# A change to a kernel

A Trainium2 kernel in raw Bass. Each change is traced through the code before it is run; then its result is given, and at the end why.

## The inputs

From the reference program:

~~~python
kernel_name = 'mk_macaron_d1_jaxref_r8_83ef56'
~~~

The reference program's inputs, by name, type and shape:

~~~text
L0_attn_x: float32 [8, 512, 128]
L0_attn_wq: float32 [128, 128]
L0_attn_bq: float32 [128]
L0_attn_wk: float32 [128, 128]
L0_attn_bk: float32 [128]
L0_attn_wv: float32 [128, 128]
L0_attn_bv: float32 [128]
L0_attn_wo: float32 [128, 128]
L0_attn_bo: float32 [128]
L0_attn_gamma: float32 [128]
L0_attn_beta: float32 [128]
L0_ffn_router_w: float32 [64, 128]
L0_ffn_w_gate: float32 [64, 128, 96]
L0_ffn_w_up: float32 [64, 128, 96]
L0_ffn_w_down: float32 [64, 96, 128]
L0_ffn_ws_gate_up: float32 [128, 192]
L0_ffn_ws_down: float32 [96, 128]
~~~

## The kernel

This version passes the check below. Parts that the changes do not touch are left out, as marked.

~~~python
from contextlib import ExitStack
import concourse.bass as bass
from concourse import mybir
F32 = mybir.dt.float32
BF16 = mybir.dt.bfloat16
U32 = mybir.dt.uint32
I32 = mybir.dt.int32
ALU = mybir.AluOpType
ACT = mybir.ActivationFunctionType
X = mybir.AxisListType.X
P = 128
def macaron_kernel(nc, x_in, wq, bq, wk, bk, wv, bv, wo, bo, gamma, beta,
                   router_w, w_gate, w_up, w_down, ws_gate_up, ws_down, out):
    B, S, D = x_in.shape
    T = B * S
    NT = T // P
    E, _, F = w_gate.shape
    K8, C = 8, 64
    NP2 = E // 2
    GT = 4
    NG = NT // GT
    NQ = E // 4
    XW = D + E
    H, HD = 16, 8
    HS = S // H
    NH = P // HS
    NPART = 3
    LR = NPART * (NPART + 1) // 2 * HD
    CR = P // 2
    ER = CR + LR
    MR = ER + HD
    BT = 4
    NB = T // BT
    HC = C // 2
    EG = P // HC
    NK = E // EG
    SCALE = float(HD) ** -0.5
    MINUS_ONES = -(1.0 + 0x3F80 * 2.0 ** -23 + 2.0 ** -8)
    LN_EPS = 1e-5
    NBUF = 4
    NPB = 8
    HEAD = 6
    AW = 19072
    assert NH * HS == P and C * 2 == P and T % (P * GT) == 0
    x_rows = x_in.rearrange("b s d -> (b s) d")
    out_rows = out.rearrange("b s d -> (b s) d")
    xw_dram = [nc.dram_tensor(f"dispatch_rows{p}", [T, XW], F32, kind="Internal").ap() for p in range(2)]
    parts_dram = nc.dram_tensor("qk_parts", [4, NH, 2 * NPART, P, HS], BF16, kind="Internal").ap()
    ctx_dram = nc.dram_tensor("ctx", [4, P, 512], F32, kind="Internal").ap()
    acc_dram = [nc.dram_tensor(f"sums{p}", [2 * T + 2 * P, D], F32, kind="Internal").ap() for p in range(2)]
    list_dram = [nc.dram_tensor(f"lists{p}", [2, E, HC], F32, kind="Internal").ap() for p in range(2)]
    with ExitStack() as ctx:
        def sb(name, shape, dt=F32):
            return ctx.enter_context(nc.sbuf_tensor(name, shape, dt))
        def sem(name):
            return ctx.enter_context(nc.semaphore(name))
        def wait(eng, s, value):
            if isinstance(s, Event):
                s, value = s.sem, value + s.base
            if isinstance(value, int) and value <= 0:
                return
            eng.wait_ge(s, value)
        def wait_each(eng, *waits):
            ready, taken = [], []
            for s, value in waits:
                if isinstance(s, Event):
                    s, value = s.sem, value + s.base
                if not isinstance(value, int):
                    count = eng.alloc_register()
                    eng.reg_mov(count, value)
                    taken.append(count)
                    value = count
                elif value <= 0:
                    continue
                ready.append((s, value))
            for s, value in ready:
                eng.wait_ge(s, value)
            for count in taken:
                eng.free_register(count)
        def wait_apart(eng, *waits):
            wait_each(eng, (s_cst, 1), *waits)
        x_sb = sb("x_sb", [P, NT, D])
        z_sb = sb("z_sb", [P, NT * D])
        xT_all = z_sb[:]
        wgu_sb = sb("wgu_sb", [P, E, 2 * F])
        wd_sb = sb("wd_sb", [F, E, D])
        wsgu_sb = sb("wsgu_sb", [P, 2 * F])
        wsd_sb = sb("wsd_sb", [F, D])
        rw_sb = sb("rw_sb", [E, D])
        rwT = sb("rwT", [P, E])
        ident = sb("ident", [P, P])
        identb = sb("identb", [P, P], BF16)
        weight_of = sb("weight_of", [P, P // BT], BF16)
        block_base = sb("block_base", [P, NB // 2])
        spare = sb("spare", [P, 2])
        count = [sb(f"count{i}", [P, 2]) for i in range(2)]
        first_of = sb("first_of", [P, 3 * P])
        group_of = sb("group_of", [P, 2, EG])
        picked = [sb(f"picked{i}", [P, 2, EG]) for i in range(2)]
        pick_r = [sb(f"pick{i}", [P, 2]) for i in range(2)]
        row_f = [sb(f"row_f{i}", [P, 4]) for i in range(2)]
        sidx = sb("sidx", [P, NP2], U32)
        sums_sb = sb("sums_sb", [P, 4 * D])
        sum_r = [sums_sb[:, i * 2 * D:(i + 1) * 2 * D] for i in range(2)]
        stats = sb("stats", [P, NT, 6])
        mv = sb("mv", [P, NT, 2])
        rstd = sb("rstd", [P, NT])
        power = sb("power", [P, NT])
        xn_sb = sb("xn_sb", [P, 2, GT, D])
        arena = sb("arena", [P, AW])
        used = [0]
        def carve(words, start=None):
            if start is not None:
                used[0] = start
            a = used[0]
            used[0] += words
            assert used[0] <= AW, used[0]
            return arena[:, a:a + words]
        d_r = [carve(GT * E) for _ in range(2)]
        e_r = [carve(GT * E) for _ in range(2)]
        top_r = [carve(GT * K8) for _ in range(2)]
        w_r = [carve(GT * E) for _ in range(2)]
        m_r = [carve(GT) for _ in range(2)]
        den_r = [carve(GT) for _ in range(2)]
        xT_r = [carve(GT * P) for _ in range(2)]
        gT = [carve(2 * P) for _ in range(2)]
        hT = [carve(2 * P) for _ in range(2)]
        sil = [carve(2 * F) for _ in range(2)]
        assert used[0] <= 2 * H * P
        lists = carve(2 * NT * E, 2 * H * P)
        key = lists[:, 0:NT * E // 2].bitcast(BF16)
        KT = lists[:, NT * E:NT * E + NB // 2]
        small = lists[0:E, NT * E + NB // 2:NT * E + NB // 2 + (3 + BT) * C]
        candidates = lists[0:E, NT * E + NB // 2 + (3 + BT) * C:NT * E + NB // 2 + (3 + 2 * BT) * C]
        block_top = small[:, 0:C]
        block_bits, block_key = [small[:, i * C:(i + 1) * C].bitcast(I32) for i in (1, 2)]
        block_bit = [small[:, (3 + b) * C:(4 + b) * C].bitcast(I32) for b in range(BT)]
        cand = carve(C)
        merged = carve(2 * C)
        slots = carve(C)
        kc = carve(NP2)
        tok_row = carve(NP2)
        gidx = carve(NP2).bitcast(U32)
        NGB = 16
        gat_at = used[0]
        gat_all = carve(NGB * XW)
        gat = [gat_all[:, k * XW:(k + 1) * XW] for k in range(NGB)]
        hid = [carve(2 * F) for _ in range(2)]
        y_r = [carve(2 * D) for _ in range(2)]
        same = [carve(3 * P) for _ in range(3)]
        shh = [carve(GT * P) for _ in range(2)]
        shu = [carve(GT * P) for _ in range(2)]
        QC = H * P
        q_st = [carve(QC // 2, 0 if i == 0 else None).bitcast(BF16) for i in range(NBUF)]
        k_st = [carve(QC // 2).bitcast(BF16) for i in range(NBUF)]
        p_r = [carve(H * HS) for _ in range(NPB)]
        v_all = carve(NBUF * NH * 4 * 32)
        v_r = [v_all[:, i * NH * 128:(i + 1) * NH * 128].rearrange("p (g k c) -> p g k c", g=NH, k=4) for i in range(NBUF)]
        list_row = lists
        shs = [xT_r[0], xT_r[1]]
        xn_r = [carve(P) for _ in range(2)]
        xTt_r = [carve(P) for _ in range(2)]
        qk_r = [carve(2 * P) for _ in range(2)]
        res_r = [carve(2 * P) for _ in range(2)]
        part_r = [carve(3 * P).bitcast(BF16) for _ in range(2)]
        ctx_r = [carve(H * HS) for _ in range(2)]
        num_r = [carve(P) for _ in range(2)]
        den2_r = [carve(P) for _ in range(2)]
        cT_r = [carve(P) for _ in range(2)]
        mx_r = [carve(NH * 4) for _ in range(2)]
        mhl_r = [carve(NH * 4).bitcast(BF16) for _ in range(2)]
        mT_r = [carve(P // 2).bitcast(BF16)[0:32, :] for _ in range(2)]
        PAIRS = ((0, 3, 0), (0, 2, 3 * HD), (0, 1, 5 * HD), (1, 3, 6 * HD), (2, 3, ER))
        def heads(stack, rows, g):
            return stack[rows, g * 512:(g + 1) * 512]
        wqk_raw = sb("wqk_raw", [P, 2 * D])
        wqk_sb = sb("wqk_sb", [P, 2 * D])
        wv_sb = sb("wv_sb", [P, D])
        wo_sb = sb("wo_sb", [P, D])
        bqk_sb = sb("bqk_sb", [P, 2])
        bv_sb = sb("bv_sb", [P, 32])
        bo_sb = sb("bo_sb", [P, D])
        gamma_sb = sb("gamma_sb", [P, D])
        beta_sb = sb("beta_sb", [P, D])
        statz = sb("statz", [P, NT, 6])
        mvz = sb("mvz", [P, NT, 2])
        rstdz = sb("rstdz", [P, NT])
        negm = sb("negm", [P, NT])
        psum = ctx.enter_context(nc.psum_tensor("psum", [P, 8 * 512], F32))
# ... lines 190 to 224 left out
            def __init__(self, name, p):
                self.sem, self.base = ffn_sems[name], p * totals[name]
# ... lines 227 to 300 left out
        def use(kind, t):
            if isinstance(t, int):
                return where[kind, t]
            return 5 * t + (where[kind, 10] - 50)
        def lap(n, r, ring, per):
            return n * (per // ring) + (per - r * (per // ring))
        block = ctx.enter_context(nc.Block())
        @block.sync
        def _(sp):
# ... lines 310 to 327 left out
            def expert_weights(c):
                w, t = ((w_gate, wgu_sb[:, :, 0:F]), (w_up, wgu_sb[:, :, F:2 * F]), (w_down, wd_sb))[c // 8]
                part = slice(c % 8 * E // 8, (c % 8 + 1) * E // 8)
                sp.dma_start(t[:, part, :], w.rearrange("e k n -> k e n")[:, part, :]).then_inc(s_wexp, 16)
            def store_weights(f, g, r):
                ts = f.tiles[g]
                wait(sp, f.w, g + 1)
                sp.dma_start(xw_dram[f.p].rearrange("(i p) c -> p i c", p=P)[:, ts.start:ts.stop, D:XW],
                             w_r[r].rearrange("p (i e) -> p i e", i=GT)[:, 0:len(ts), :]).then_inc(f.ws[r].sem, 16)
            def ffn(f):
                def store_w(g, r):
                    store_weights(f, g, r)
# ... lines 340 to 348 left out
                def store_base(g, r):
                    wait(sp, f.shx if g < NG - 3 else f.shl, g + 1 if g < NG - 3 else g - (NG - 3) + 1)
                    sp.dma_start(acc_dram[f.p][T:2 * T, :].rearrange("(i p) d -> p i d", p=P)[:, bass.ds(g * GT, GT), :],
                                 x_sb[:, bass.ds(g * GT, GT), :]).then_inc(f.base[r].sem, 16)
                def store_list(h):
                    wait(sp, f.lst, h + 1)
                    sp.dma_start(list_dram[f.p][h], slots[0:E, h * HC:(h + 1) * HC]).then_inc(f.lsd.sem, 16)
                def load_rows(c):
                    part = slice(c * 4 * P, (c + 1) * 4 * P)
                    sp.dma_start(list_row[:, part], list_dram[f.p].rearrange("(o h) e c -> o (h e c)", o=1)[:, part].to_broadcast([P, 4 * P]))\
                      .then_inc(f.lrow[c].sem, 16)
# ... lines 360 to 386 left out
            def attention():
                def max_rows(t, r):
                    sp.wait_ge(a_read, use("m", t) + 1)
                    sp.dma_start(q_st[r][MR:MR + 2, :], mT_r[r % 2]).then_inc(a_mrow[r], 16)
                def stack_store(t, r):
                    sp.wait_ge(a_parts, t + 1)
                    sp.dma_start(parts_dram[r].rearrange("g c p s -> p (g c) s"),
                                 part_r[r % 2].rearrange("p (c s) -> p c s", s=HS)).then_inc(a_pst, 16)
# ... lines 395 to 413 left out
                def stack_load(t, r):
                    wait_each(sp, (a_ST, 16 * (t - 3)), (a_pst, 16 * t + 16))
                    queries_load(t, r)
                    if isinstance(t, int) and t == 0:
                        return
                    keys_load(t, r)
                def ctx_store(t, r):
                    sp.wait_ge(a_cx, t + 1)
                    sp.dma_start(ctx_dram[r], ctx_r[r % 2]).then_inc(a_cst, 16)
                def ctx_load(t, r):
                    wait_each(sp, (a_use, use("o", t - 2) + 1 if not isinstance(t, int) or t >= 2 else 0),
                              (a_cst, 16 * t + 16))
                    for k, dst in enumerate((num_r, den2_r)):
                        src = ctx_dram[r].rearrange("(g x) c -> g (x c)", g=NH)[:, k * HD * 512:(k + 1) * HD * 512]
                        sp.dma_start(dst[r % 2].rearrange("p (g s) -> p g s", g=NH),
                                     src.rearrange("g (p s) -> p g s", s=HS)).then_inc(a_cd[r % 2], 16)
                sp.wait_ge(s_vini, 1)
                sp.wait_ge(s_kini, 1)
                def first_rest():
                    parts = parts_dram[0].rearrange("g c (d j) s -> (c d) g (j s)", d=HD)
                    for first, last, row in PAIRS[3:]:
                        n, src = (last - first) * HD, NPART * HD
                        sp.dma_start(q_st[0][row:row + n, :], parts[first * HD:last * HD]).then_inc(a_late, 16)
                        sp.dma_start(k_st[0][row:row + n, :], parts[src:src + n]).then_inc(a_late, 16)
# ... lines 438 to 446 left out
                def step(n, r, end=NT):
                    mid = not isinstance(n, int)
                    if mid or n + 3 < end:
                        stack_load(n + 3, (r + 3) % NBUF)
                    if mid or n >= 1:
                        ctx_store(n - 1, (r - 1) % NBUF)
                        ctx_load(n - 1, (r - 1) % NBUF)
                    if mid or n + 1 < end:
                        max_rows(n + 1, (r + 1) % NBUF)
                    if mid or n + 4 < end:
                        stack_store(n + 4, r)
                def store_tokens(g):
# ... lines 459 to 489 left out
        def _(pool):
# ... lines 491 to 526 left out
            def token_rstd(f, g):
                ts = f.tiles[g]
                tiles = slice(ts.start, ts.stop)
                wait(pool, f.aggr, ts.stop)
                pool.tensor_scalar(rstd[:, tiles], mv[:, tiles, 1], LN_EPS, None, ALU.add).then_inc(f.ve.sem, 1)
                wait(pool, f.ve, g + 1)
                pool.tensor_tensor(rstd[:, tiles], rstd[:, tiles], power[:, 0:len(ts)], ALU.pow).then_inc(f.rs.sem, 1)
# ... lines 534 to 546 left out
                def shared_mul(g, r):
                    wait(pool, f.shs, g + 1)
                    wait(pool, f.shc, g + 1)
                    wait(pool, f.sho, g - 1)
                    pool.tensor_tensor(shh[r][0:F, :], shs[r][0:F, :], shu[r][0:F, :], ALU.mult).then_inc(f.shh.sem, 1)
                def shared_add(g):
                    wait(pool, f.shy, g + 1)
                    xs = x_sb[:, g * GT:(g + 1) * GT, :]
                    pool.tensor_tensor(xs, xs, z_sb[:, g * GT * P:(g + 1) * GT * P].rearrange("p (i d) -> p i d", i=GT),
                                       ALU.add).then_inc(f.shx.sem, 1)
# ... lines 557 to 568 left out
                def gather(k):
                    wait(pool, f.gtp, (k - NGB) // 2 + 1 if k >= NGB else 0)
                    wait(pool, f.pk, (k - NGB) // 2 + 1 if k >= NGB else 0)
                    wait(pool, f.idx, 1 + k // NK)
                    pool.indirect_dma_start(out=gat[k % NGB], out_offset=None, in_=xw_dram[f.p],
                                            in_offset=bass.IndirectOffsetOnAxis(ap=gidx[:, k:k + 1], axis=0),
                                            ).then_inc(f.gat[k % NGB].sem, 16)
# ... lines 576 to 615 left out
            def clear_stacks():
                wait(pool, ffns[0].smc, NQ)
                pool.memset(v_all, 1.0).then_inc(s_vini, 1)
                pool.wait_ge(s_vini, 1)
            def center(t, r):
                if t == GT:
                    root(GT, NT)
                normal(t, r)
                residual(t, r)
            def root(first, last):
                nth = {1: 1, GT: 2, NT: 3}[last]
                pool.wait_ge(a_aggr, last)
                pool.tensor_scalar(rstd[:, first:last], mv[:, first:last, 1], LN_EPS, None, ALU.add).then_inc(a_ve, 1)
                pool.wait_ge(a_ve, nth)
                pool.tensor_tensor(rstd[:, first:last], rstd[:, first:last], power[:, first:last], ALU.pow).then_inc(a_rs, 1)
                pool.wait_ge(a_rs, nth)
            def normal(t, r):
                xt = x_sb[:, bass.ds(t, 1), :].rearrange("p a d -> p (a d)")
                wait(pool, a_use, use("x", t - 2) + 1 if not isinstance(t, int) or t >= 2 else 0)
                wait(pool, a_zb, t - 1)
                pool.tensor_tensor(xn_r[r % 2], xt, mv[:, bass.ds(t, 1), 0].to_broadcast([P, D]), ALU.subtract)\
# ... lines 637 to 640 left out
            def residual(t, r):
                xt = x_sb[:, bass.ds(t, 1), :].rearrange("p a d -> p (a d)")
                pool.wait_ge(a_xn, t + 1)
                pool.tensor_tensor(z_sb[:, bass.ds(t * P, P)], xn_r[r % 2], bo_sb[:], ALU.add).then_inc(a_zb, 1)
                pool.tensor_tensor(xt, xt, beta_sb[:], ALU.add).then_inc(a_xb, 1)
            def split(t, r):
# ... lines 647 to 649 left out
                waits = [(a_read, use("q", t) + 1)]
                if not isinstance(t, int) or t >= 2:
                    waits.append((a_pst, 16 * (t - 1)))
                if t == 2:
# ... lines 654 to 662 left out
            def attention():
# ... lines 664 to 670 left out
                def z_gamma(g):
                    ts = ffns[1].tiles[g]
                    z = z_sb[:, ts.start * P:ts.stop * P].rearrange("p (i d) -> p i d", d=P)
                    pool.wait_ge(a_zn, ts.stop)
                    pool.tensor_tensor(z, z, gamma_sb[:].unsqueeze(1).to_broadcast([P, len(ts), P]), ALU.mult).then_inc(a_fin1, 1)
                def context(t, r):
                    pool.wait_ge(a_rc, t + 1)
                    wait(pool, a_use, use("o", t - 2) + 1 if not isinstance(t, int) or t >= 2 else 0)
                    pool.tensor_tensor(cT_r[r % 2], num_r[r % 2], den2_r[r % 2], ALU.mult).then_inc(a_ct, 1)
                split(2, 2)
# ... lines 681 to 720 left out
        def _(dve):
            def variance(first, last, stat, aggr):
                for i in range(first, last):
                    wait(dve, stat, i + 1)
                    dve.bn_aggr(mv[:, i, :], stats[:, i, :]).then_inc(aggr.sem if isinstance(aggr, Event) else aggr, 1)
            def token_stats(f, g):
                for i in range(g * GT, (g + 1) * GT):
                    dve.bn_stats(stats[:, i, :], x_sb[:, i, :]).then_inc(f.stat.sem, 1)
                variance(g * GT, (g + 1) * GT, f.stat, f.aggr)
            def v_copy(t, r):
                dve.wait_ge(a_use, use("v", t) + 1)
                wait(dve, a_PV, 4 * (t - 3))
                b = bv_sb[:].rearrange("p (k c) -> p k c", k=4).unsqueeze(1).to_broadcast([P, NH, 4, HD])
                dve.tensor_tensor(v_r[r][:, :, :, 0:HD], bank[7][:, 0:P].rearrange("p (g k c) -> p g k c", g=NH, k=4),
                                  b, ALU.add).then_inc(a_read, 1)
# ... lines 736 to 747 left out
            def neg_mean(f, g):
                tiles = slice(f.tiles[g].start, f.tiles[g].stop)
                wait(dve, f.rs, g + 1)
                dve.scalar_tensor_tensor(out=negm[:, tiles], in0=mv[:, tiles, 0], scalar=-1.0, in1=rstd[:, tiles],
                                         op0=ALU.mult, op1=ALU.mult).then_inc(f.nb.sem, 1)
            def neg_max(f, g, r):
                n = len(f.tiles[g])
                lg = bank[2 + r][:, 0:n * E].rearrange("p (j e) -> p j e", j=n)
                wait(dve, f.lg, g + 1)
                wait(dve, f.ex, g - 1)
                dve.tensor_reduce(m_r[r][:, 0:n], lg, X, ALU.max, negate=True).then_inc(f.mx.sem, 1)
# ... lines 759 to 778 left out
            def ffn(f):
# ... lines 780 to 802 left out
                def link(ins):
                    step[0] += 1
                    ins.then_inc(f.rnd.sem, 1)
                    wait(dve, f.rnd, step[0])
                def top_list(dst, src, done=None, last=False):
                    for c in range(0, HC, 8):
# ... lines 809 to 811 left out
                        else:
                            link(dve.max(dst[:, c:c + 8], src))
                        if not (last and final):
                            if done and final:
                                wait(dve, done, 1)
                            link(dve.match_replace(src, dst[:, c:c + 8], src, 0.0))
                def top_blocks(h):
                    part = slice(h * HC, (h + 1) * HC)
                    top_list(cand[:, part], KT, last=h == 1)
                def merge_blocks(h):
                    part, first = slice(h * HC, (h + 1) * HC), 2 * h * HC
                    link(dve.tensor_copy(merged[0:E, first:first + HC], cand[0:E, part]))
                    link(dve.tensor_copy(merged[0:E, first + HC:first + 2 * HC], cand[E:2 * E, part]))
                    top_list(block_top[:, part], merged[0:E, 0:first + 2 * HC], last=h == 1)
# ... lines 826 to 841 left out
                def top_tokens(h):
                    top_list(slots[0:E, h * HC:(h + 1) * HC], candidates[:, 0:(h + 1) * BT * HC], f.lst, last=h == 1)
# ... lines 844 to 850 left out
                def shared_add(g):
                    wait(dve, f.shy, g + 1)
                    xs = x_sb[:, g * GT:(g + 1) * GT, :]
                    dve.tensor_tensor(xs, xs, z_sb[:, g * GT * P:(g + 1) * GT * P].rearrange("p (i d) -> p i d", i=GT),
                                      ALU.add).then_inc(f.shl.sem, 1)
# ... lines 856 to 904 left out
                def sum_copy(q):
                    r = q % 2
                    wait(dve, f.sm, q + 1)
                    wait(dve, f.sca, 16 * 2 * (q - 1))
                    dve.tensor_copy(sum_r[r], bank[6][:, 0:2 * D]).then_inc(f.smc.sem, 1)
# ... lines 910 to 924 left out
                        sum_copy(q)
                    if q + 2 < NQ:
                        match(q + 2)
                    if q:
                        sum_copy(q)
                    if q + 2 < NQ:
                        pick(q + 2)
                    if q == 0:
                        open_blocks(1)
                    if q == 1:
                        top_tokens(1)
                    if q == 2:
                        indices(1)
                assert step[0] == totals["list_step"], step[0]
                def next_stats(g, now=False):
                    dve.wait_ge(s_xl[g], 16)
                    for j in range(GT):
                        dve.bn_stats(stats[:, bass.ds(g * GT + j, 1), :].rearrange("p a c -> p (a c)"),
                                     x_sb[:, bass.ds(g * GT + j, 1), :].rearrange("p a d -> p (a d)")).then_inc(a_stat, 1)
                        if now:
                            variance(j, j + 1, a_stat, a_aggr)
                if f.p == 1:
                    return
                for i in range(NBUF):
                    dve.memset(k_st[i][3 * P // 4:P, :].bitcast(F32), MINUS_ONES).then_inc(s_kset, 1)
                    dve.memset(q_st[i][CR:ER, QC // 2:QC], 0.0).then_inc(s_kset, 1)
                dve.wait_ge(s_kset, 2 * NBUF)
                for i in range(NBUF):
                    ins = dve.memset(k_st[i][CR:ER, 0:QC // 2], 0.0)
                ins.then_inc(s_kini, 1)
                dve.wait_ge(s_watt, 16 * 13)
                for i in range(2):
                    dve.tensor_copy(wqk_sb[:, i * D:(i + 1) * D].rearrange("k (d j) -> k d j", d=HD),
                                    wqk_raw[:, i * D:(i + 1) * D].rearrange("k (j d) -> k d j", d=HD)).then_inc(s_wqk, 1)
                next_stats(0, True)
                next_stats(1)
                next_stats(2)
                dve.wait_ge(s_vini, 1)
                split(0, 0)
                v_copy(0, 0)
                next_stats(3)
                next_stats(4)
                split(1, 1)
                v_copy(1, 1)
                for g in range(5, NG):
                    next_stats(g)
            def attention():
                variance(GT, NT, a_stat, a_aggr)
                def row_max(t, r, p):
                    dve.wait_ge(a_S, 8 * t + (p + 1))
                    src = psum[:, (p % 2) * 1024:(p % 2) * 1024 + 1024].rearrange("p (a k) -> p a k", a=2)
                    dve.tensor_reduce(mx_r[r % 2][:, p:p + 9:8], src, X, ALU.max).then_inc(a_mx, 1)
                def max_high(t, r):
                    dve.wait_ge(a_mx, 8 * t + 8)
                    dve.tensor_copy(mhl_r[r % 2][:, 0:4 * NH], mx_r[r % 2]).then_inc(a_hi, 1)
                def max_low(t, r):
                    dve.wait_ge(a_hi, t + 1)
                    dve.tensor_tensor(mhl_r[r % 2][:, 4 * NH:8 * NH], mx_r[r % 2], mhl_r[r % 2][:, 0:4 * NH],
                                      ALU.subtract).then_inc(a_hl, 1)
                def ctx_div(t, r):
                    dve.wait_ge(a_cd[r % 2], lap(t, r % 2, 2, 16 * 2))
                    dve.reciprocal(den2_r[r % 2], den2_r[r % 2]).then_inc(a_rc, 1)
                    if t < NT - 2:
                        return
                    dve.wait_ge(a_rc, t + 1)
                    wait(dve, a_use, use("o", t - 2) + 1)
                    dve.tensor_tensor(cT_r[r % 2], num_r[r % 2], den2_r[r % 2], ALU.mult).then_inc(a_ctl, 1)
                def z_add(t):
                    dve.wait_ge(a_use, use("o", t) + 1)
                    dve.wait_ge(a_zb, t + 1)
                    z = z_sb[:, bass.ds(t * P, P)]
                    dve.tensor_tensor(z, bank[7][:, 0:P], z, ALU.add).then_inc(a_read, 1)
                def z_stats(t):
                    dve.wait_ge(a_read, use("o", t) + 1)
                    dve.bn_stats(statz[:, bass.ds(t, 1), :].rearrange("p a c -> p (a c)"),
                                 z_sb[:, bass.ds(t * P, P)]).then_inc(a_zs, 1)
                for p in range(8):
                    row_max(0, 0, p)
                    if p == 3:
                        v_copy(2, 2)
                max_high(0, 0)
                max_low(0, 0)
                for p in range(HEAD):
                    row_max(1, 1, p)
                def z_var(g):
                    for t in ffns[1].tiles[g]:
                        dve.wait_ge(a_zs, t + 1)
                        dve.bn_aggr(mvz[:, t, :], statz[:, t, :]).then_inc(a_za, 1)
                def z_neg_mean(g):
                    ts = ffns[1].tiles[g]
                    tiles = slice(ts.start, ts.stop)
                    dve.wait_ge(a_zrs, g + 1)
                    dve.scalar_tensor_tensor(out=negm[:, tiles], in0=mvz[:, tiles, 0], scalar=-1.0, in1=rstdz[:, tiles],
                                             op0=ALU.mult, op1=ALU.mult).then_inc(a_znm, 1)
                def x_add(g):
                    ts = ffns[1].tiles[g]
                    z = z_sb[:, ts.start * P:ts.stop * P].rearrange("p (i d) -> p i d", d=P)
                    xs = x_sb[:, ts.start:ts.stop, :]
                    dve.wait_ge(a_xb, ts.stop)
                    dve.wait_ge(a_fin1, g + 1)
                    dve.tensor_tensor(xs, xs, z, ALU.add).then_inc(a_fin, 1)
                def x_stats(g, first=0, last=GT):
                    dve.wait_ge(a_fin, g + 1)
                    for i in ffns[1].tiles[g][first:last]:
                        dve.bn_stats(stats[:, i, :], x_sb[:, i, :]).then_inc(ffns[1].stat.sem, 1)
                def x_var(g):
                    ts = ffns[1].tiles[g]
                    variance(ts.start, ts.stop, ffns[1].stat, ffns[1].aggr)
                def xT_copy(g):
                    f = ffns[1]
                    wait(dve, f.xtp, g + 1)
                    wait(dve, f.xns[g % 2], 16 * (g // 2 + 1))
                    dve.tensor_copy(xT_all[:, g * GT * P:(g + 1) * GT * P], bank[g % 2][:]).then_inc(f.xts.sem, 1)
                def scored(g):
                    neg_max(ffns[1], g, g % 2)
                def routed(g):
                    top(ffns[1], g, g % 2)
                for n in range(NT):
                    r = n % NBUF
                    at = lambda k: (r + k) % NBUF
                    for p in range(8):
                        ahead, part = divmod(HEAD + p, 8)
                        if n + 1 + ahead < NT:
                            row_max(n + 1 + ahead, at(1 + ahead), part)
                            if part == 7:
                                max_high(n + 1 + ahead, at(1 + ahead))
                                max_low(n + 1 + ahead, at(1 + ahead))
                        if p == 0 and n >= 6 and n % GT == 2:
                            z_var((n - 6) // GT)
                        if p == 1 and n >= 8 and n % GT == 0:
                            neg_mean(ffns[1], (n - 8) // GT)
                        if p == 2 and n >= 2:
                            ctx_div(n - 2, at(-2))
                        if p == 3 and n >= 6 and n % GT == 2:
                            z_neg_mean((n - 6) // GT)
                        if p == 3 and n >= 7 and n % GT == 3:
                            x_add((n - 7) // GT)
                        if p == 3 and n + 3 < NT:
                            v_copy(n + 3, at(3))
                        if p in (5, 6) and n >= 7 and n % GT == 3:
                            x_stats((n - 7) // GT, 2 * (p - 5), 2 * (p - 4))
                        if p == 6 and n >= 2:
                            z_add(n - 2)
                        if p == 7 and n >= 7 and n % GT == 3:
                            x_var((n - 7) // GT)
                        if n == NT - 2 and p == 1:
                            xT_copy(0)
                        if n == NT - 2 and p == 7:
                            xT_copy(1)
                            scored(0)
                        if n == NT - 1 and p == 1:
                            xT_copy(2)
                            scored(1)
                            routed(0)
                        if n == NT - 1 and p == 4:
                            xT_copy(3)
                            scored(2)
                            ctx_div(NT - 2, (NT - 2) % NBUF)
                            routed(1)
                    if n >= 2:
                        z_stats(n - 2)
                z_add(NT - 2)
                z_stats(NT - 2)
                z_var(7)
                neg_mean(ffns[1], 6)
                routed(2)
                z_neg_mean(7)
                scored(3)
                routed(3)
                scored(4)
                ctx_div(NT - 1, (NT - 1) % NBUF)
                scored(5)
                x_add(7)
                x_stats(7)
                x_var(7)
                z_add(NT - 1)
                z_stats(NT - 1)
                z_var(8)
                neg_mean(ffns[1], 7)
                z_neg_mean(8)
                routed(4)
                x_add(8)
                x_stats(8)
                x_var(8)
                scored(6)
                routed(5)
                neg_mean(ffns[1], 8)
                scored(7)
                routed(6)
                routed(7)
                scored(8)
                routed(8)
            ffn(ffns[0])
            attention()
            ffn(ffns[1])
        @block.scalar
        def _(act):
            def route_exps(f, g, r, first=0, last=GT):
                ts = f.tiles[g][first:last]
                if first == 0:
                    wait(act, f.mx, g + 1)
                    wait(act, f.es, g - 1)
                    wait(act, f.rep, f.tiles[g - 2].stop if g >= 2 else 0)
                for j in range(first, first + len(ts)):
                    ins = act.activation(e_r[r][:, j * E:(j + 1) * E], bank[2 + r][:, j * E:(j + 1) * E], ACT.Exp,
                                         bias=m_r[r][:, j:j + 1])
                if ts.stop == f.tiles[g].stop:
                    ins.then_inc(f.ex.sem, 1)
            def ffn(f):
                def normalise(g, r):
                    wait(act, f.nb, g + 1)
                    wait(act, f.xns[r], 16 * (g // 2))
                    wait(act, f.xtp, g - 1)
                    for j in range(GT):
                        t = g * GT + j
                        ins = act.activation(xn_sb[:, r, j, :], x_sb[:, t, :], ACT.Identity,
                                             scale=rstd[:, t:t + 1], bias=negm[:, t:t + 1])
                    ins.then_inc(f.xn.sem, 1)
                    wait(act, f.xn, g + 1)
                    act.dma_start(xw_dram[f.p].rearrange("(i p) c -> p i c", p=P)[:, g * GT:(g + 1) * GT, 0:D],
                                  xn_sb[:, r, :, :]).then_inc(f.xns[r].sem, 16)
                def transposed(g, r):
                    wait(act, f.xtp, g + 1)
                    act.activation(xT_all[:, g * GT * P:(g + 1) * GT * P], bank[r][:], ACT.Copy).then_inc(f.xts.sem, 1)
                if f.p == 0:
                    normalise(0, 0)
                    normalise(1, 1)
                    transposed(0, 0)
                    for g in range(NG):
                        if g + 2 < NG:
                            normalise(g + 2, g % 2)
                        if g + 1 < NG:
                            transposed(g + 1, (g + 1) % 2)
                        route_exps(f, g, g % 2)
                def shared_up(g, r):
                    wait(act, f.shp, g + 1)
                    wait(act, f.shh, g - 1)
                    act.activation(shs[r][0:F, :], bank[r][0:F, :], ACT.Silu).then_inc(f.shs.sem, 1)
                    act.activation(shu[r][0:F, :], bank[2 + r][0:F, :], ACT.Copy).then_inc(f.shc.sem, 1)
                def shared_out(g, r):
                    wait(act, f.sho, g + 1)
                    act.activation(z_sb[:, bass.ds(g * (GT * P), GT * P)], bank[4 + r][:], ACT.Copy, scale=0.5).then_inc(f.shy.sem, 1)
                shared_up(0, 0)
                shared_up(1, 1)
                shared_out(0, 0)
                with act.Fori(1, NG // 2) as i:
                    for r in range(2):
                        shared_up(2 * i + r, r)
                        shared_out(2 * i + (r - 1), 1 - r)
                shared_out(NG - 1, 1)
                def weigh(q):
                    r = q % 2
                    wait(act, f.y, q + 1)
                    wait(act, f.pk, q + 1)
                    wait(act, f.sm, q - 1)
                    for j in range(2):
                        act.activation(y_r[r][:, j * D:(j + 1) * D], bank[1][:, j * D:(j + 1) * D], ACT.Copy,
                                       scale=pick_r[r][:, j:j + 1]).then_inc(f.ys.sem, 1)
                def slots_copy(q):
                    r = q % 2
                    wait(act, f.gtp, q + 1)
                    wait(act, f.gu, q - 1)
                    act.activation(gT[r], bank[0][:, 0:2 * P], ACT.Copy).then_inc(f.gts.sem, 1)
                def silu(q):
                    r = q % 2
                    wait(act, f.gu, q + 1)
                    wait(act, f.hid, q - 1)
                    act.activation(sil[r].rearrange("p (j c) -> p j c", j=2),
                                   bank[2 + r][:, 0:4 * F].rearrange("p (j c) -> p j c", j=2)[:, :, 0:F],
                                   ACT.Silu).then_inc(f.sil.sem, 1)
                def hidden_copy(q):
                    r = q % 2
                    wait(act, f.htp, q + 1)
                    wait(act, f.y, q - 1)
                    act.activation(hT[r][0:F, :], bank[4][0:F, 0:2 * P], ACT.Copy).then_inc(f.htc.sem, 1)
                slots_copy(0)
                silu(0)
                slots_copy(1)
                hidden_copy(0)
                for q in range(NQ):
                    if q + 1 < NQ:
                        silu(q + 1)
                    weigh(q)
                    if q + 2 < NQ:
                        slots_copy(q + 2)
                    if q + 1 < NQ:
                        hidden_copy(q + 1)
            def attention():
                def xT_copy(t, r):
                    act.wait_ge(a_use, use("x", t) + 1)
                    act.activation(xTt_r[r % 2], bank[7][:, 0:P], ACT.Copy).then_inc(a_read, 1)
# ... lines 1216 to 1222 left out
                def max_copy(t, r):
                    act.wait_ge(a_use, use("m", t) + 1)
                    if not isinstance(t, int) or t >= 2:
                        act.wait_ge(a_mrow[(r - 2) % NBUF], lap(t - 2, (r - 2) % NBUF, NBUF, 16))
                    act.activation(mT_r[r % 2], bank[7][0:32, 0:P // 2].bitcast(BF16), ACT.Copy).then_inc(a_read, 1)
                def ctx_copy(t, r):
                    act.wait_ge(a_PV, 4 * t + 4)
                    if not isinstance(t, int) or t >= 2:
                        act.wait_ge(a_cd[r % 2], lap(t - 2, r % 2, 2, 16 * 2))
                    act.activation(ctx_r[r % 2], bank[6][:, :], ACT.Copy).then_inc(a_cx, 1)
                def z_norm(t):
                    z = z_sb[:, t * P:(t + 1) * P]
                    act.wait_ge(a_znm, t // GT + 1 if t < NT - 1 else NG + 1)
                    act.activation(z, z, ACT.Identity, scale=rstdz[:, t:t + 1], bias=negm[:, t:t + 1]).then_inc(a_zn, 1)
# ... lines 1237 to 1283 left out
                def turned(g):
                    ts = f.tiles[g]
                    wait(act, f.xtp, g + 1)
                    if g < NG - 2:
                        wait(act, f.xns[g % 2], 16 * (g // 2 + 1))
                    act.activation(xT_all[:, ts.start * P:ts.stop * P], bank[g % 2][:, 0:len(ts) * P], ACT.Copy)\
                       .then_inc(f.xts.sem, 1)
                def z_norms(ts):
                    for t in ts:
                        z_norm(t)
                def x_norms(ts):
                    for t in ts:
                        x_norm(t)
# ... lines 1297 to 1318 left out
        def _(pe):
            def transposes(f, g, r, first=0, last=GT):
                ts = f.tiles[g][first:last]
                if first == 0:
                    wait(pe, f.xn, g + 1)
                    wait(pe, f.xts, g - 1)
                for t in ts:
                    kept = f.p == 0 or t >= NT - 2 * GT
                    tokens = xn_sb[:, t // GT % 2, t % GT, :] if kept else z_sb[:, t * P:(t + 1) * P]
                    j = t - f.tiles[g].start
                    ins = pe.transpose(bank[r][:, j * P:(j + 1) * P], tokens, ident[:])
                if ts.stop == f.tiles[g].stop:
                    ins.then_inc(f.xtp.sem, 1)
            def logits(f, g, r, first=0, last=GT):
                ts = f.tiles[g][first:last]
                if first == 0:
                    wait(pe, f.xts, g + 1)
                    wait(pe, f.ex, g - 1)
                for t in ts:
                    j = t - f.tiles[g].start
                    ins = pe.matmul(bank[2 + r][:, j * E:(j + 1) * E], xT_all[:, t * P:(t + 1) * P], rwT[:],
                                    start=True, stop=True)
                if ts.stop == f.tiles[g].stop:
                    ins.then_inc(f.lg.sem, 1)
# ... lines 1343 to 1350 left out
                def up(g, r):
                    wait(pe, f.shc, g - 1)
                    pe.matmul(bank[r][0:F, :], wsgu_sb[:, 0:F], xT_all[:, bass.ds(g * (GT * P), GT * P)],
                              start=True, stop=True)
                    pe.matmul(bank[2 + r][0:F, :], wsgu_sb[:, F:2 * F], xT_all[:, bass.ds(g * (GT * P), GT * P)],
                              start=True, stop=True).then_inc(f.shp.sem, 1)
# ... lines 1357 to 1398 left out
                down(NG - 2, 0)
                down(NG - 1, 1)
                pe.wait_ge(s_wexp, 16 * 24)
                def slots_t(q):
                    r = q % 2
                    wait(pe, f.gts, q)
                    for j in range(2):
                        k = 2 * q + j
                        wait(pe, f.gat[k % NGB], 16 * (k // NGB + 1))
                        ins = pe.transpose(bank[0][:, j * P:(j + 1) * P], gat[k % NGB][:, 0:D], ident[:])
                    ins.then_inc(f.gtp.sem, 1)
                def gate_up(q):
                    r = q % 2
                    wait(pe, f.gts, q + 1)
                    wait(pe, f.hid, q - 1)
                    for j in range(2):
                        for i in range(EG):
                            e = q % (NQ // 2) * 2 * EG + j * EG + i
                            ins = pe.matmul(bank[2 + r][i * HC:(i + 1) * HC, j * 2 * F:(j + 1) * 2 * F],
                                            gT[r][:, j * P + i * HC:j * P + (i + 1) * HC], wgu_sb[:, e, :],
                                            start=True, stop=True, tile_position=(0, i * HC))
                    ins.then_inc(f.gu.sem, 1)
                def hidden_t(q):
                    r = q % 2
                    wait(pe, f.hid, q + 1)
                    wait(pe, f.htc, q)
                    for j in range(2):
                        ins = pe.transpose(bank[4][0:F, j * P:(j + 1) * P], hid[r][:, j * F:(j + 1) * F], ident[:])
                    ins.then_inc(f.htp.sem, 1)
                def down_e(q):
                    r = q % 2
                    wait(pe, f.htc, q + 1)
                    wait(pe, f.ys, 2 * q)
                    for j in range(2):
                        for i in range(EG):
                            e = q % (NQ // 2) * 2 * EG + j * EG + i
                            ins = pe.matmul(bank[1][i * HC:(i + 1) * HC, j * D:(j + 1) * D],
                                            hT[r][0:F, j * P + i * HC:j * P + (i + 1) * HC], wd_sb[:, e, :],
                                            start=True, stop=True, tile_position=(0, i * HC))
                    ins.then_inc(f.y.sem, 1)
                def sums(q):
                    r = q % 2
                    a, b = same[q % 3][:, 0:P], same[q % 3][:, P:3 * P]
                    wait(pe, f.eq, 2 * q + 2)
                    wait(pe, f.ys, 2 * q + 2)
                    wait(pe, f.smc, q)
                    pe.matmul(bank[6][:, 0:D], a, y_r[r][:, 0:D], start=True, stop=False)
                    pe.matmul(bank[6][:, 0:D], b[:, 0:P], y_r[r][:, D:2 * D], start=False, stop=True)
                    pe.matmul(bank[6][:, D:2 * D], b[:, P:2 * P], y_r[r][:, D:2 * D], start=True, stop=True)\
                      .then_inc(f.sm.sem, 1)
                wait(pe, f.shc, NG)
                slots_t(0)
                gate_up(0)
                slots_t(1)
                wait(pe, f.shy, NG)
                hidden_t(0)
                for q in range(NQ):
                    if q + 1 < NQ:
                        gate_up(q + 1)
                    down_e(q)
                    if q == 2:
                        places(1)
                    if q + 2 < NQ:
                        slots_t(q + 2)
                    if q + 1 < NQ:
                        hidden_t(q + 1)
                    sums(q)
            pe.wait_ge(s_cst, 2)
            pe.wait_ge(s_wr, 16)
            pe.transpose(bank[7][:, 0:E], rw_sb[:], ident[0:E, 0:E]).then_inc(s_rwp, 1)
            def attention():
                def misc(kind, t):
                    i = use(kind, t)
                    wait(pe, a_read, i)
                def xT(t, r):
                    pe.wait_ge(a_xn, t + 1)
                    misc("x", t)
                    pe.transpose(bank[7][:, 0:P], xn_r[r % 2], ident[:]).then_inc(a_use, 1)
                def qk(t, r):
                    misc("q", t)
                    for i in range(2):
                        ins = pe.matmul(bank[7][:, i * P:(i + 1) * P], wqk_sb[:, i * D:(i + 1) * D], xTt_r[r % 2],
                                        start=True, stop=True)
                    ins.then_inc(a_use, 1)
                def v(t, r):
                    misc("v", t)
                    for g in range(NH):
                        for jj in range(4):
                            ins = pe.matmul(bank[7][jj * 32:(jj + 1) * 32, g * 32:(g + 1) * 32],
                                            xTt_r[r % 2][:, g * HS:(g + 1) * HS],
                                            wv_sb[:].rearrange("e (k jj d) -> e jj k d", k=4, jj=4)[:, jj, :, :],
                                            start=True, stop=True, tile_position=(0, jj * 32))
                    ins.then_inc(a_use, 1)
                def maxT(t, r):
                    pe.wait_ge(a_hl, t + 1)
                    misc("m", t)
                    pe.transpose(bank[7][0:32, 0:P // 2].bitcast(BF16), mhl_r[r % 2], identb[:]).then_inc(a_use, 1)
                def proj(t, r):
                    if isinstance(t, int) and t >= NT - 2:
                        pe.wait_ge(a_ctl, t - (NT - 3))
                    else:
                        pe.wait_ge(a_ct, t + 1)
                    misc("o", t)
                    pe.matmul(bank[7][:, 0:D], cT_r[r % 2], wo_sb[:], start=True, stop=True).then_inc(a_use, 1)
                def scores(t, r, p):
                    g, qt = p // 4, p % 4
                    if p == 0:
                        pe.wait_ge(a_stk[r], lap(t, r, NBUF, 16 * 16) - (16 * 4 if r == 0 else 0))
                    wait(pe, a_mx, 8 * t + (p - 1))
                    low, high = slice(0, LR), slice(CR, ER)
                    cols = slice(qt * P, (qt + 1) * P)
                    pe.matmul(bank[2 * p % 4][:, :], heads(q_st[r], low, g)[:, cols], heads(k_st[r], low, g),
                              start=True, stop=True, tile_position=(0, 0))
                    pe.matmul(bank[2 * p % 4 + 1][:, :], heads(q_st[r], high, g)[:, cols], heads(k_st[r], high, g + 2),
                              start=True, stop=True, tile_position=(CR, 0)).then_inc(a_S, 1)
                def scores_t(t, r, tau):
                    kt, g = tau // 4, tau % 4
                    if tau == 0:
                        pe.wait_ge(a_mrow[r], lap(t, r, NBUF, 16))
                    if tau == 0 and isinstance(t, int) and t == 0:
                        pe.wait_ge(a_late, 16 * 4)
                    wait(pe, a_P, 16 * t + (tau - 1))
                    rows = slice(0, MR + 2)
                    keys = heads(k_st[r], rows, g)[:, kt * P:(kt + 1) * P]
                    pe.matmul(bank[4 + tau % 2][:, :], keys, heads(q_st[r], rows, g), start=True, stop=True)\
                      .then_inc(a_ST, 1)
                def pv(t, r, kt):
                    pe.wait_ge(a_P, 16 * t + (4 * kt + 4))
                    if kt == 0:
                        wait(pe, a_cx, t)
                        pe.wait_ge(a_read, use("v", t) + 1)
                    for g in range(NH):
                        ins = pe.matmul(bank[6][32 * g:32 * g + 32, :], v_r[r][:, g, kt, :], p_r[(4 * kt + g) % NPB],
                                        start=(kt == 0), stop=(kt == 3), tile_position=(0, 32 * g))
                    ins.then_inc(a_PV, 1)
                def step(n, r, end=NT):
                    mid = not isinstance(n, int)
                    at = lambda k: (r + k) % NBUF
                    for tau in range(16):
                        if tau == 0 and (mid or n + 4 < end):
                            xT(n + 4, r)
                        if tau == 4 and (mid or n + 4 < end):
                            qk(n + 4, r)
                        if tau == 14 and (mid or n >= 2):
                            proj(n - 2, at(-2))
                        if not mid and n == NT - 2 and tau == 6:
                            pe.wait_ge(a_mx, 8 * NT)
                            transposes(ffns[1], 0, 0)
                        if not mid and (n, tau) in ((NT - 2, 11), (NT - 1, 2), (NT - 1, 10)):
                            g = 2 * (n - (NT - 2)) + tau // 8
                            transposes(ffns[1], g, g % 2)
                            logits(ffns[1], g - 1, (g - 1) % 2)
                        scores_t(n, r, tau)
                        if tau == 7 and (mid or n + 3 < end):
                            v(n + 3, at(3))
                        if tau == 11 and (mid or n + 1 < end):
                            maxT(n + 1, at(1))
                        if tau == 3 and (mid or n >= 1):
                            pv(n - 1, at(-1), 3)
                        if tau % 4 == 3 and tau > 3:
                            pv(n, r, tau // 4 - 1)
                        if tau % 4 == 1:
                            ahead, p = divmod(HEAD + tau // 2, 8)
                            if mid or n + 1 + ahead < end:
                                scores(n + 1 + ahead, at(1 + ahead), p)
                                scores(n + 1 + ahead, at(1 + ahead), p + 1)
                pe.wait_ge(s_wqk, 2)
                wait(pe, ffns[0].smc, NQ)
                def prep(t):
                    xT(t, t)
                    qk(t, t)
                    if t < 3:
                        v(t, t)
                for t in range(2):
                    prep(t)
                for p in range(8):
                    if p == 1:
                        xT(2, 2)
                    if p == 2:
                        qk(2, 2)
                    if p == 4:
                        v(2, 2)
                    if p == 5:
                        xT(3, 3)
                    if p == 6:
                        qk(3, 3)
                    scores(0, 0, p)
                for p in range(HEAD):
                    scores(1, 1, p)
                    if p == 0:
                        maxT(0, 0)
                for n in range(NBUF):
                    step(n, n)
                with pe.Fori(1, NT // NBUF - 1) as i:
                    for r in range(NBUF):
                        step(NBUF * i + r, r)
                for n in range(NT - NBUF, NT):
                    step(n, n % NBUF)
                f = ffns[1]
                proj(NT - 2, (NT - 2) % NBUF)
                pv(NT - 1, (NT - 1) % NBUF, 3)
                logits(f, 3, 1)
                transposes(f, 4, 0)
                transposes(f, 5, 1)
                logits(f, 4, 0)
                logits(f, 5, 1)
                proj(NT - 1, (NT - 1) % NBUF)
                transposes(f, 6, 0)
                logits(f, 6, 0)
                transposes(f, 7, 1)
                logits(f, 7, 1)
                transposes(f, 8, 0)
                logits(f, 8, 0)
            ffn(ffns[0])
            attention()
            ffn(ffns[1])
_INS = ["L0_attn_x", "L0_attn_wq", "L0_attn_bq", "L0_attn_wk", "L0_attn_bk", "L0_attn_wv", "L0_attn_bv", "L0_attn_wo",
        "L0_attn_bo", "L0_attn_gamma", "L0_attn_beta", "L0_ffn_router_w", "L0_ffn_w_gate", "L0_ffn_w_up",
        "L0_ffn_w_down", "L0_ffn_ws_gate_up", "L0_ffn_ws_down"]
def kernel(**inputs):
    import numpy as np
    import concourse.bacc as bacc
    from concourse.bass_utils import run_bass_kernel_spmd
    nc = bacc.Bacc("TRN2", target_bir_lowering=False, num_devices=1)
    arrays, args = {}, []
    for name in _INS:
        a = np.ascontiguousarray(inputs[name])
        arrays[f"in_{name}"] = a
        args.append(nc.dram_tensor(f"in_{name}", a.shape, mybir.dt.from_np(a.dtype), kind="ExternalInput").ap())
    out = nc.dram_tensor("out_x", inputs["L0_attn_x"].shape, F32, kind="ExternalOutput").ap()
    macaron_kernel(nc, *args, out)
    r = run_bass_kernel_spmd(nc, [arrays], core_ids=[0])
    return r.results[0]["out_x"]
~~~

## The check

Each version is built for the chip and then run in the instruction-level simulator with its race detector on. The run must end, and the outputs must be finite and agree with the reference within bounds. A version can fail by a data race, a semaphore race, a deadlock, NaN or inf, wrong values, a read of memory that it has not written, or a refusal by the build. The simulator fills memory that was never written with NaN and refuses most reads of bytes that still belong to an earlier tile.

## Change 1, to the kernel above

~~~diff
--- before.py
+++ after.py
@@ -39,7 +39,7 @@
     LN_EPS = 1e-5
     NBUF = 4
     NPB = 8
-    HEAD = 6
+    HEAD = 4
     AW = 19072
     assert NH * HS == P and C * 2 == P and T % (P * GT) == 0
     x_rows = x_in.rearrange("b s d -> (b s) d")
@@ -1067,7 +1067,7 @@
                             z_add(n - 2)
                         if p == 7 and n >= 7 and n % GT == 3:
                             x_var((n - 7) // GT)
-                        if n == NT - 2 and p == 1:
+                        if n == NT - 2 and p == 4:
                             xT_copy(0)
                         if n == NT - 2 and p == 7:
                             xT_copy(1)
@@ -1541,10 +1541,10 @@
                             qk(n + 4, r)
                         if tau == 14 and (mid or n >= 2):
                             proj(n - 2, at(-2))
-                        if not mid and n == NT - 2 and tau == 6:
+                        if not mid and n == NT - 2 and tau == 9:
                             pe.wait_ge(a_mx, 8 * NT)
                             transposes(ffns[1], 0, 0)
-                        if not mid and (n, tau) in ((NT - 2, 11), (NT - 1, 2), (NT - 1, 10)):
+                        if not mid and (n, tau) in ((NT - 2, 14), (NT - 1, 2), (NT - 1, 10)):
                             g = 2 * (n - (NT - 2)) + tau // 8
                             transposes(ffns[1], g, g % 2)
                             logits(ffns[1], g - 1, (g - 1) % 2)
~~~

### Trace

1. Hunks in order.
   - `HEAD` 6→4: moves the split of score blocks between tiles on the PE queue (`scores`, banks 0-3, `a_S`) and the Vector queue (`row_max`, `mx_r`, `a_mx`, then `mhl_r`, `a_hl`).
   - Vector `xT_copy(0)`: p 1→4 at n = NT-2 (reads bank 0, writes `z_sb`, `xts`).
   - PE `transposes(ffns[1], 0, 0)` with its `a_mx` wait: tau 6→9.
   - PE `transposes(1)` and `logits(0)`: tau 11→14 (banks 1 and 2).

2. Coverage of blocks. The PE prologue issues scores(0,0..7) and scores(1,0..3). In step n, tau 1, 5, 9, 13 give HEAD+tau//2 = 4, 6, 8, 10: (n+1; 4,5), (n+1; 6,7), (n+2; 0,1), (n+2; 2,3). The Vector loop gives HEAD+p = 4..11: the same order. Every block is issued once, so `a_S` at `8 * t + (p + 1)` and `a_mx` at `8 * t + (p - 1)` keep their meaning. A middle trip, n=10: tile 11 blocks 4-7, tile 12 blocks 0-3.

3. Banks 0-3. Block p uses `2 * p % 4` and the next bank; its wait needs the maximum of block p-2, across tile borders too (8t-1 at p=0). The pair of banks is therefore read out before reuse, and HEAD does not enter this.

4. Can `maxT(n+1)` at tau 11 now wait on too late a Vector item? `max_low(n+1)` moves from p=1 to p=3, behind `neg_mean` (p=1) and `ctx_div(n-2)` (p=2). Before the change, tau 9 issued score HEAD+5, which already needed the maximum at HEAD+3, the p=3 item. So PE at tau 11 already depended on those Vector items; no new steady-state cycle arises. The p=3 maximum and `max_low` precede `v_copy(n+3)`, whose product is at tau 7, in any case. The p=3 maximum needs score (n+1,7) at tau 5, which needs only p=1.

5. The other Vector waits in the step: row_max at p=4,5 needs tau 9; p=6,7 needs tau 13, whose second score needs p=5. `z_add(n-2)` at p=6 needs `proj` at tau 14, after tau 13. PE next stops at tau 1 of step n+1, on p=7. No circle.

6. Buffer reuse. `max_high(n+2)` overwrites `mhl_r` that `maxT(n)` read. It follows a maximum of scores(n+2,7), issued in step n+1 tau 5, long after `maxT(n)` in step n-1. The Trainium skill states that MATMULs complete in program order, so `a_S` covers it. `mx_r` is touched on the Vector engine only in unchanged order.

7. Stacks: scores(n+2,0) moves from tau 5 to tau 9 and still waits on `a_stk[r]`. `stack_load(t)` waits for `a_ST` 16*(t-3), meaning scores_t(t-4) done; scores(t-4) ended in step t-5, earlier still on PE. Closed for reuse; `queries_load` and `keys_load` are left out.

8. Tail, NT=32 (group calls 0..8). Step 29 issues (31; 0..3); step 30 issues (31; 4,5) at tau 1 and (31; 6,7) at tau 5, nothing at 9 or 13. At tau 9 `pe.wait_ge(a_mx, 8 * NT)` wants 256, reached by row_max(31,7) at Vector p=3. Before it stand z_var(6) and ctx_div(28), fed by earlier steps. Had `xT_copy(0)` stayed at p=1 it would block those maxima; at p=4 it follows them. Bank 0 is free for the transpose.

9. maxT(31) at tau 11 needs p=3: reached before `xT_copy(0)`, though `z_neg_mean(6)` stands between; its `a_zrs` producer `z_rstd` is left out, but z_var(6) has run at p=0.

10. Tau 14: g = 0 + 14//8 = 1, correct. `proj(28)` comes first, then transposes(1) into bank 1, then logits(0) waiting `xts` 1 from p=4. Vector p=6 `z_add(28)` needs that earlier `proj`; p=7 needs `xtp` 2 and `lg` 1. Does the later tau starve ACT's `route_exps(0)`? Its `f.mx` came from `scored(0)` after `z_add(28)`, hence already behind tau 14's `proj`. No extra `a_P` wait separates them.

11. Step 31: tau 2 gives g=2, tau 10 gives g=3; `xts` counts 1 and 2 are met from step 30. Order 0,1,2,3 is kept, so bank 0 and 1 reuse is guarded by `wait(pe, f.xts, g - 1)`. The order of bank 7 users (x, q, v, m, o) is untouched, so `use` indices hold.

12. Weighing: the riskiest access is the transpose into bank 0 at step 30, closed by the `a_mx` 256 wait with `xT_copy(0)` after row_max(31,7). Residual risk lies in unseen scalar and pool order. The forecast is a pass.

Verdict before the run: it passes the check (chance of passing: 88 in 100).

### Result

The version passed the check. It also gave the right result on a Trainium2 chip.

## Why change 1 passed

A near version deadlocked:

~~~text
DeadlockException: Deadlock detected!
simulate(): machine quiescent with 7 timeline(s) still parked — deadlock:
  Core 0: DVE waits for PE, PE waits for DVE.
  The program has branches, so an instruction said to be still to come may never run.
  Core 0: DVE is stuck at I-4909 (EventSemaphore, just before kernel.py:1037): xT_in_psum (Sem121) is 8 and must be >= 9. PE I-10501 (Matmult, kernel.py:1329) would add 1, but comes 4 instructions after I-10497, where PE is stuck; 8 more instructions would add to it.
[cut]
~~~

From that version to this one:

~~~diff
--- before.py
+++ after.py
@@ -1068,5 +1068,5 @@
                         if p == 7 and n >= 7 and n % GT == 3:
                             x_var((n - 7) // GT)
-                        if n == NT - 2 and p == 1:
+                        if n == NT - 2 and p == 4:
                             xT_copy(0)
                         if n == NT - 2 and p == 7:
~~~

The place most easily broken is the cross-queue order in step NT-2, with NT=32. PE reaches `pe.wait_ge(a_mx, 8 * NT)`, 256, before `transposes(ffns[1], 0, 0)`. `xT_copy(0)` on the Vector queue waits for that transpose.

With `HEAD = 4`, trips p=0 to 3 of n=30 issue row_max(31, 4) to row_max(31, 7). The 256th `a_mx` increment therefore comes at p=3, and `if n == NT - 2 and p == 4:` puts the copy after it. With HEAD at 6 the last maximum fell at p=1, which is why p=1 served there.

The near version differs only in p=1. Its Vector queue has 248+6=254 maxima when it reaches the copy, and the two missing ones stand behind it. The message fits: DVE holds on `xT_in_psum`, 8 where 9 is needed (eight from the first ffn, plus the first group of the second). The producer I-10501, at the transpose line, is 4 instructions past the stuck I-10497. The last of the group's four transposes increments, so I-10497 stands at the waits before the first of them. The message says `PE waits for DVE`, and of those waits only the 256 one is short of a Vector increment.

The rule comes from the code: each queue runs in order, and neither wait can be met by work behind the other.

The trace in hindsight. The forecast was right. Step 8 decided it, and its sentence "Had `xT_copy(0)` stayed at p=1 it would block those maxima" is what the near version's run showed.

One false remark, in step 5: "PE next stops at tau 1 of step n+1, on p=7". `xT` at tau 0 already has `misc("x", t)`, a wait on `a_read`, and `z_add` at p=6 increments `a_read`. That item is earlier than p=7, so "No circle" stands.

Step 7 left `queries_load` and `keys_load` open, step 9 `z_rstd`, and step 12 the scalar and pool order. The pass, and the right result on the chip, settle these for this version. The trace's other counts, including 256 and the group numbers, recount correctly.

To carry over. When a lookahead constant shifts work between trips of one engine's loop, recount at which trip the last item is issued. Check that every one-off wait placed by a fixed trip number still follows the increments that the other engine needs first.
